# Patch embedding, attention and a two-choice mixture-of-experts feed-forward layer

A Trainium2 kernel in raw Bass, and a series of changes to it. Each change is traced through the code, then its result is given.

The first phases normalise and embed image patches, run attention over pairs of sequences and scatter the normalised token rows into `xg_d`, with `CAP` = 864 rows for each of `NE` = 8 experts. In the last phase `steps` drives five engines through steps -1 to 8: step t prepares expert t + 1, runs the first product of expert t and the second product of expert t - 1. The first product goes through the three PSUM tensors of `f1b` in `NQ` = 12 parts; the second goes through `f2b` in `NB` = 7 row blocks, which become `y1`, are weighted into `y2`, and are added to `out` by indirect scatters. Counting semaphores order the engines, with thresholds computed from the step number `t`, which is a register expression inside the hardware loop. `Chain` keeps on the Python side the count of `mchain` that `choose` waits for.

## The inputs

The reference program's inputs, by name, type and shape:

~~~text
x: float32 [32, 3, 64, 64]
txt: float32 [32, 128, 192]
L0_tok_ln_gamma: float32 [3840]
L0_tok_ln_beta: float32 [3840]
L0_tok_W: float32 [3840, 192]
L0_tok_b: float32 [192]
L0_attn_W_Q: float32 [12, 192, 64]
L0_attn_W_K: float32 [12, 192, 64]
L0_attn_W_V: float32 [12, 192, 64]
L0_attn_W_O: float32 [768, 192]
L0_ffn_Wr: float32 [192, 8]
L0_ffn_w1: float32 [8, 192, 768]
L0_ffn_b1: float32 [8, 768]
L0_ffn_w2: float32 [8, 768, 192]
L0_ffn_b2: float32 [8, 192]
~~~

## The kernel

This version passes the check below. Parts that the changes do not touch are left out, as marked.

~~~python
from contextlib import ExitStack
import concourse.bass as bass
from concourse import mybir
F32 = mybir.dt.float32
F16 = mybir.dt.float16
BF16 = mybir.dt.bfloat16
I32 = mybir.dt.int32
U32 = mybir.dt.uint32
ALU = mybir.AluOpType
ACT = mybir.ActivationFunctionType
X = mybir.AxisListType.X
P = 128
EPS = 1e-5
D = 192
NI, IT, TT = 32, 16, 128
SEQ = IT + TT
TOK = NI * SEQ
H, DH = 12, 64
HD = H * DH
NE, FF = 8, 768
CAP = int(TOK / NE * 1.5)
WC, EC, TC, ROW = D, D + 2, D + 3, D + 4
XP = 18
WS = 64.0
QS = 8.0
RS = 1024.0
NPAIR_A = 2
NPAIR = NPAIR_A + NI // 2
UNITS = 8
KB = [[(0, 0, 128)], [(128, 0, 64), (0, 64, 64)], [(64, 0, 128)]]
BLK = [P] * (CAP // P) + ([CAP % P] if CAP % P else [])
NB = len(BLK)
FB = CAP // P
HALF = CAP // 2
NQ = 12
def head_of(pos):
    g, r = divmod(pos, 3)
    return 6 * (g // 2) + g % 2 + 2 * r
TERMS = [(0, 0, 0), (0, 1, 1), (0, 2, 2), (1, 0, 0), (1, 1, 1)]
def build(nc, x, txt, gam, bet, wemb, bemb, wq, wk, wv, wo, wr, w1, b1, w2, b2, out):
    himg_d = nc.dram_tensor("himg_d", (NI * IT, D), F32, kind="Internal").ap()
    vimg_d = nc.dram_tensor("vimg_d", (NI * IT, 2, HD), F16, kind="Internal").ap()
    xg_d = nc.dram_tensor("xg_d", (NE * CAP, ROW), I32, kind="Internal").ap()
    with ExitStack() as ctx:
        def sb(name, shape, dt, c=ctx):
            return c.enter_context(nc.sbuf_tensor(name, shape, dt))
        def sem(name):
            return ctx.enter_context(nc.semaphore(name))
        def ps(name, shape, dt):
            return ctx.enter_context(nc.psum_tensor(name, shape, dt))
# ... lines 51 to 130 left out
        def load192(eng, dst, src, s):
            n = 0
            for b, parts in enumerate(KB):
                for r, p0, k in parts:
                    eng.dma_start(dst(b, p0, k), src(r, k)).then_inc(s, 16)
                    n += 1
            return n
        SPLITS = [(0, 0), (1, 1), (2, 0), (3, 1)]
        LDW = [16 * 6, 16 * 12, 16 * 6, 16 * (12 + 4)]
        def split_hi(a, n, what, place):
            a.wait_ge(ld_w[n], LDW[n])
            if what < 3:
                a.activation(wqkvh[:, what, 0:HD], stage[:, place, 0:HD], ACT.Copy, scale=QS)
                a.activation(wqkvh[:, what, HD:3 * HD], stage[:, place, HD:3 * HD], ACT.Copy, scale=WS).then_inc(sp_hi, 1)
            else:
                a.activation(wrh[:, :, :], wr32[:, :, :], ACT.Copy, scale=RS)
                a.activation(woh[:, :, :], stage[:, place, 0:6 * D].rearrange("p (c n) -> p c n", n=D),
                             ACT.Copy, scale=WS).then_inc(sp_hi, 1)
        def split_lo(v, n, what, place):
            v.wait_ge(ld_w[n], LDW[n])
            v.wait_ge(sp_hi, n + 1)
            if what < 2:
                v.scalar_tensor_tensor(wqkvl[:, what, 0:HD], stage[:, place, 0:HD], QS, wqkvh[:, what, 0:HD],
                                       ALU.mult, ALU.subtract)
                v.scalar_tensor_tensor(wqkvl[:, what, HD:3 * HD], stage[:, place, HD:3 * HD], WS,
                                       wqkvh[:, what, HD:3 * HD], ALU.mult, ALU.subtract).then_inc(sp_lo, 1)
            elif what == 3:
                v.scalar_tensor_tensor(wrl[:, :, :], wr32[:, 0:2, :], RS, wrh[:, 0:2, :], ALU.mult, ALU.subtract)
                v.scalar_tensor_tensor(wol[:, :, :], stage[:, place, 0:6 * D].rearrange("p (c n) -> p c n", n=D), WS,
                                       woh[:, :, :], ALU.mult, ALU.subtract).then_inc(sp_lo, 1)
        TBANK = [ptp[0][:, :], ptp[1][:, :]] + [b[:, :].bitcast(F16) for b in sps]
        TSIZE = [8, 8, 8, 6]
        def evac_t(eng, w, z, odd):
            for q in range(odd, 4, 2):
                n = TSIZE[q]
                eng.wait_ge(e_tp, 8 * w + 4 * z + q + 1)
                if w and q == odd:
                    eng.wait_ge(e_mm, 2 * (w - 1) + z + 1)
                dst = tte[:, 30 * z + 8 * q:30 * z + 8 * q + n, :]
                src = TBANK[q][:, 0:n * P].rearrange("p (n q) -> p n q", n=n)
                if odd:
                    eng.tensor_copy(dst, src).then_inc(e_td, 1)
                else:
                    eng.activation(dst, src, ACT.Copy).then_inc(e_ta, 1)
        OFF = [(1, 1), (1, 0), (1, 2), (0, 1), (2, 1)]
        with nc.Block() as block:
# ... lines 177 to 228 left out
            def _(g):
# ... lines 230 to 254 left out
                g.iota(iota8[:, :], pattern=[[1, NE]], base=0, channel_multiplier=0,
                       allow_small_or_imprecise_dtypes=True).then_inc(c_set, 1)
                g.iota(zid, pattern=[[P, NB], [1, 1]], base=TOK, channel_multiplier=1).then_inc(c_set, 1)
                g.wait_ge(c_set, 21)
                g.affine_select(out=seli[:, :], in_=seli[:, :], compare_op=ALU.is_ge, fill=0.0, base=0,
# ... lines 260 to 264 left out
                def weights(a):
                    if a == 0:
                        g.wait_ge(ld_gm, 16)
                        g.tensor_scalar(gm64[:, :], gm[:, :, :].rearrange("p a f -> p (a f)"), WS, None, ALU.mult).then_inc(e_wg, 1)
                        g.wait_ge(e_wg, 1)
                    g.wait_ge(ld_we[a], 16)
                    g.tensor_tensor(wg[:, 15 * a:15 * a + 15, :], wst[:, a, :, :],
                                    gm64[:, 15 * a:15 * a + 15].unsqueeze(2).broadcast_to((P, 15, D)), ALU.mult).then_inc(e_wg, 1)
                def scale(w):
                    g.wait_ge(e_var, w + 1)
                    g.tensor_tensor(ers[:, w:w + 1], eve[:, w:w + 1], halfc[:, 0:1], ALU.pow).then_inc(e_rs, 1)
                    g.wait_ge(e_rs, 2 * w + 1)
                    g.tensor_tensor(enm[:, w:w + 1], eng[:, w:w + 1], ers[:, w:w + 1], ALU.mult).then_inc(e_rs, 1)
                weights(0)
                scale(0)
# ... lines 280 to 289 left out
            def _(a):
                def window(w):
                    if w:
                        a.wait_ge(e_lo, w)
                        a.wait_ge(e_hi, w)
                    a.wait_ge(e_rs, 2 * w + 2)
                    rows_ = pad[:, :, :, 16 * w:16 * w + 16].rearrange("p c r w -> p (c r) w")
                    shifted = bass.AP(tensor=rows_.tensor, offset=rows_.offset, ap=[rows_.ap[0], [1, 3], rows_.ap[1], rows_.ap[2]])
                    a.activation(nx[:, :, :, :], shifted, ACT.Identity, bias=enm[:, w:w + 1], scale=ers[:, w:w + 1]).then_inc(e_nx, 1)
                    if w >= 2:
                        a.wait_ge(e_tp, 8 * (w - 1))
                    a.activation(nxh[:, w % 2].rearrange("p s (r c) -> p s r c", c=16), shifted, ACT.Identity,
                                 bias=enm[:, w:w + 1], scale=ers[:, w:w + 1]).then_inc(e_hi, 1)
                def weights(h):
                    a.wait_ge(e_wg, 2 + h)
                    a.activation(weh[:, 15 * h:15 * h + 15, :], wg[:, 15 * h:15 * h + 15, :], ACT.Copy).then_inc(e_wh, 1)
                weights(0)
                window(0)
# ... lines 308 to 315 left out
            def _(v):
# ... lines 317 to 323 left out
                def stats(w):
                    for s, (r0, c0) in enumerate(OFF):
                        for c in range(3):
                            last = v.bn_stats(est[:, w, 3 * s + c, :],
                                              pad[:, c, r0:r0 + 16, c0 + 16 * w:c0 + 16 * w + 16])
                    last.then_inc(ec, 1)
                    v.wait_ge(ec, 5 + 2 * w)
                    v.bn_aggr(emv[:, w, :], est[:, w, :, :].rearrange("p a b -> p (a b)")).then_inc(ec, 1)
                    v.wait_ge(ec, 6 + 2 * w)
                    v.tensor_scalar(eng[:, w:w + 1], emv[:, w, 0:1], -1.0, None, ALU.mult)
                    v.tensor_scalar(eve[:, w:w + 1], emv[:, w, 1:2], EPS, None, ALU.add).then_inc(e_var, 1)
                def weights(h):
                    v.wait_ge(e_wh, h + 1)
                    v.tensor_tensor(wel[:, 15 * h:15 * h + 15, :], wg[:, 15 * h:15 * h + 15, :],
                                    weh[:, 15 * h:15 * h + 15, :], ALU.subtract).then_inc(e_wl, 1)
                def out_of_psum(w):
                    v.wait_ge(e_mm, 2 * w + 2)
                    v.wait_ge(e_cb, 1)
                    v.scalar_tensor_tensor(him[:, w, :], ops[:, 0:D], 1.0 / WS, cb[:, :], ALU.mult, ALU.add).then_inc(e_him, 1)
                stats(0)
                stats(1)
# ... lines 345 to 383 left out
                def products(w, z):
                    pe.wait_ge(e_ta, 4 * w + 2 * z + 2)
                    pe.wait_ge(e_td, 4 * w + 2 * z + 2)
                    if z == 0 and w:
                        pe.wait_ge(e_him, w)
                    for n in range(30):
                        mm = pe.matmul(ops[:, 0:D], tte[:, 30 * z + n, :], weh[:, n, :], start=z == 0 and n == 0, stop=z == 1 and n == 29)
                        if z == 0:
                            mm = pe.matmul(ops[:, 0:D], tte[:, n, :], wel[:, n, :], start=False, stop=False)
                    mm.then_inc(e_mm, 1)
# ... lines 394 to 481 left out
        S = {n: sem(n) for n in names}
        names = "mchain w1d w2d b2d xld sel gtp gte w1hd w1ld w2hd w2ld f1d gld hhd hld f2d y1d y2d add".split()
        S.update({n: sem("m_" + n) for n in names})
        def load_w1(sp, n, place):
            wait(sp, "w1d", 16 * 4 * n)
            for b, parts in enumerate(KB):
                for r, p0, k in parts:
                    sp.dma_start(stage[p0:p0 + k, place, b * FF:(b + 1) * FF],
                                 w1[bass.ds(n, 1), r:r + k, :].rearrange("o r n -> (o r) n")).then_inc(S["w1d"], 16)
        def w1_hi(a, n, place, b):
            wait(a, "w1d", 16 * 4 * (n + 1))
            wait(a, "f1d", NQ * (n - 1))
            a.activation(w1h[:, place, b, :], stage[:, place, b * FF:(b + 1) * FF], ACT.Copy, scale=WS).then_inc(S["w1hd"], 1)
        def w1_lo(v, n, place, b):
            wait(v, "w1hd", 3 * n + b + 1)
            v.scalar_tensor_tensor(w1l[:, place, b, :], stage[:, place, b * FF:(b + 1) * FF], WS,
                                   w1h[:, place, b, :], ALU.mult, ALU.subtract).then_inc(S["w1ld"], 1)
        def isb(p):
            return not isinstance(p, int) or p >= NPAIR_A
        def wait(eng, name, v):
            if isinstance(v, int) and v <= 0:
                return
            eng.wait_ge(S[name], v)
            if eng is nc.sync and not isinstance(v, int):
                fixed(eng)
        def fixed(eng):
            eng.nop(nofuse=True)
        class Chain:
            def __init__(self, name):
                self.name, self.n = name, 0
            def done(self, ins):
                ins.then_inc(S[self.name], 1)
                self.n = self.n + 1
                return ins
            def here(self, eng):
                eng.wait_ge(S[self.name], self.n)
        SLOTS = 11
        LAG_T, LAG_V = 2, 3
        LO_EARLY = {1: 0, 2: 1, 3: 2, 4: 3, 6: 5, 7: 6, 8: 7, 9: 8}
        LO_LATE = {4: 4, 9: 9}
        SEND = {8: [(0, 0), (0, 1)], 9: [(1, 0)], 10: [(1, 1)]}
        def unit(u):
            return u // 4, u % 4
# ... lines 525 to 546 left out
            def transpose_x(p):
                wait(pe, "x16r", p + 1)
                wait(pe, "pjl", 10 * pp + 9)
                for j in range(2):
                    for b in range(3):
                        mm = pe.transpose(pjh[0][:, (3 * j + b) * P:(3 * j + b + 1) * P],
                                          x16[:, apar, j, b * P:(b + 1) * P], ident[:, :])
                mm.then_inc(S["xtp"], 1)
# ... lines 555 to 669 left out
        def step_dve(v, ch, s, par, pre, pro, attn, post, place):
            pp, pa, pq, pr = s, s - 1, s - 2, s - 3
            apar = 1 - par
            def norm(b):
                j, hb = divmod(b, 2)
                wait(v, "pvd", 8 * pa + 2 * b + 2)
                wait(v, "exd", 8 * pa + 2 * b + 2)
                wait(v, "asl", 4 * pa + b - 1)
                wait(v, "ond", 4 * pa + b)
                v.reciprocal(ri[:, :], rs[:, j, 2 * hb:2 * hb + 2, :].rearrange("p g r -> p (g r)")).then_inc(S["rid"], 1)
                wait(v, "rid", 4 * pa + b + 1)
                v.tensor_tensor(a32[:, b % 2, :, :], ops[:, 0:384].rearrange("p (h d) -> p h d", h=6),
                                ri[:, :].unsqueeze(2).broadcast_to((P, 6, DH)), ALU.mult).then_inc(S["ond"], 1)
            def proj_lo(n):
                wait(v, "pjh", 10 * pp + n + 1)
                bank = pj[n % 2]
                if n < 6:
                    v.scalar_tensor_tensor(qk[:, par, 1, n, :, :, IT:SEQ], bank[:, :].rearrange("p (t j c) -> p t j c", t=2, j=2),
                                           1.0 / WS, qk[:, par, 0, n, :, :, IT:SEQ], ALU.mult, ALU.subtract).then_inc(S["pjl"], 1)
                else:
                    j, hf = divmod(n - 6, 2)
                    v.scalar_tensor_tensor(v16[:, par, j, 1, hf * 384:(hf + 1) * 384], bank[:, 0:384], 1.0 / WS,
                                           v16[:, par, j, 0, hf * 384:(hf + 1) * 384], ALU.mult, ALU.subtract).then_inc(S["pjl"], 1)
            if isinstance(s, int) and s == 2:
                wait(v, "init", 1)
            for k in range(SLOTS + 1):
                if attn and k < UNITS:
# ... lines 697 to 699 left out
                    v.tensor_reduce(nm[:, k % 2, :], sps[k % 2][:, 0:3 * SEQ].rearrange("p (r c) -> p r c", r=3)[:, :, lo:SEQ],
                                    X, ALU.max, negate=True).then_inc(S["mxd"], 1)
                if attn and k >= 5 and k % 2 == 1:
                    norm((k - 5) // 2)
# ... lines 704 to 742 left out
        def evac_pt(f, pa, u):
            n = 7 if isb(pa) else 6
            return f(pt[:, u % 2, 0:n, :], ptp[u % 2][:, 0:n * P].rearrange("p (n c) -> p n c", n=n))
        def post_dve(v, ch, k, p):
# ... lines 747 to 749 left out
            if k == 5:
# ... lines 751 to 754 left out
                v.scalar_tensor_tensor(h1[:, :, :], po[:, 0:2 * D].rearrange("p (j n) -> p j n", j=2), 1.0 / WS, hres[:, PAR[0], :, :],
                                       ALU.mult, ALU.add).then_inc(S["h1d"], 1)
                wait(v, "h1d", p + 1)
                for j in range(2):
# ... lines 759 to 765 left out
            if k == 9:
                wait(v, "rtd", p + 1)
                v.tensor_scalar(lg[:, :, :], po[:, 0:2 * NE].rearrange("p (j e) -> p j e", j=2), 1.0 / RS, None, ALU.mult).then_inc(S["lgd"], 1)
            if k == 10:
                wait(v, "lgd", p + 1)
# ... lines 771 to 780 left out
        def place_dve(v, ch, p, k):
            B = isb(p)
# ... lines 783 to 881 left out
        def send_image(g, t, kk):
            g.indirect_dma_start(xg_d, bass.IndirectOffsetOnAxis(ap=slia[:, t, kk:kk + 1], axis=0), rimg[:, t, :], None,
                                 bounds_check=NE * CAP - 1, oob_is_err=False).then_inc(S["dspi"], 16)
        PAR = [0]
        def step_act(a, s, par, pre, pro, attn, post, place):
            pp, pa, pq = s, s - 1, s - 2
            for k in range(SLOTS + 1):
# ... lines 889 to 899 left out
                if pre and isb(s + 1) and k == 9:
# ... lines 901 to 903 left out
                    for j in range(2):
                        a.activation(qk[:, 1 - par, :, :, 1, j, 0:IT], kimg[:, :, :, bass.ds((2 * (s + 1 - NPAIR_A) + j) * IT, IT)],
                                     ACT.Copy).then_inc(S["kic"], 1)
                if pre and k == 10:
                    wait(a, "xtp", s + 2)
                    a.activation(xt[:, 1 - par, :, :].rearrange("p b (j c) -> p j b c", j=2),
                                 pjh[0][:, 0:6 * P].rearrange("p (j b c) -> p j b c", j=2, b=3), ACT.Copy).then_inc(S["xte"], 1)
                if pro and k < 10:
                    n = k
# ... lines 913 to 921 left out
                    if k < 6:
                        a.activation(qk[:, par, 0, n, :, :, IT:SEQ], bank[:, :].rearrange("p (t j c) -> p t j c", t=2, j=2),
                                     ACT.Copy, scale=1.0 / WS).then_inc(S["pjh"], 1)
                    else:
                        j, hf = divmod(k - 6, 2)
                        a.activation(v16[:, par, j, 0, hf * 384:(hf + 1) * 384], bank[:, 0:384], ACT.Copy,
                                     scale=1.0 / WS).then_inc(S["pjh"], 1)
                if attn and LAG_T <= k < LAG_T + UNITS and k % 2 == 1:
                    u = k - LAG_T
                    wait(a, "ptd", 8 * pa + u + 1)
                    wait(a, "pvd", 8 * pa + u - 1)
                    evac_pt(lambda o, i: a.activation(o, i, ACT.Copy), pa, u).then_inc(S["pta"], 1)
                if attn and k >= 5 and k % 2 == 1:
                    b = (k - 5) // 2
# ... lines 936 to 939 left out
                    a.activation(a16[:, 1 - par, j, 0, hb * 384:(hb + 1) * 384].rearrange("p (h d) -> p h d", h=6),
                                 a32[:, b % 2, :, :], ACT.Copy).then_inc(S["ash"], 1)
                if pre and k == 5:
                    wait(a, "xna", 2 * (s + 1) + 2)
                    wait(a, "xtp", s)
                    a.activation(x16[:, 1 - par, :, 0:D], xn[:, :, :], ACT.Copy).then_inc(S["xnh"], 1)
                if post:
                    p = pq
                    if k in (0, 2):
                        wait(a, "atp", 4 * p + k + 1)
                        a.activation(at[:, k // 2, 0, :, :], poh[:, 0:6 * P].rearrange("p (c q) -> p c q", c=6), ACT.Copy).then_inc(S["ata"], 1)
                    if k == 6:
                        wait(a, "l2n", 2 * p + 2)
                        if isb(p):
                            wait(a, "dsp", 64 * (p - 3))
                        a.activation(x2_of(p)[:, :, 0:D], xn2[:, :, :], ACT.Copy).then_inc(S["l2h"], 1)
                    if k == 8:
                        wait(a, "x2p", p + 1)
                        a.activation(x2t[:, :, :].rearrange("p b (j c) -> p j b c", j=2),
                                     poh[:, 0:6 * P].rearrange("p (j b c) -> p j b c", j=2, b=3), ACT.Copy).then_inc(S["x2e"], 1)
                    if k == 11:
                        wait(a, "dld", p + 1)
                        a.activation(exr[:, :, :], dl[:, :, :], ACT.Exp).then_inc(S["erd"], 1)
        def inv_std(g, c, rstd_, mv_, var, name, p):
            wait(g, var, 2 * p + 2)
            fixed(g)
            c.done(g.tensor_scalar(rstd_, mv_[:, :, 1], EPS, None, ALU.add))
            c.here(g)
            g.tensor_tensor(rstd_, rstd_, halfc[:, 0:2], ALU.pow).then_inc(S[name], 1)
        def scaled(v, h_, mv_, rstd_, xn_, p, inv, split, name):
            wait(v, inv, p + 1)
            wait(v, split, p)
            fixed(v)
            for j in range(2):
                v.tensor_scalar(xn_[:, j, :], h_[:, j, :], mv_[:, j, 0:1], rstd_[:, j:j + 1], ALU.subtract, ALU.mult).then_inc(S[name], 1)
        def x2_of(p):
            return (rows[:, PAR[0], :, 0:D] if isb(p) else rimg[:, 2 * p:2 * p + 2, 0:D]).bitcast(F16)
        def step_pool(g, c, s, par, pre, pro, attn, post, place):
# ... lines 978 to 989 left out
            def split_a(b):
                j, hb = divmod(b, 2)
                wait(g, "ash", 4 * pa + b + 1)
                dst = [a16[:, apar, j, z, hb * 384:(hb + 1) * 384].rearrange("p (h d) -> p h d", h=6) for z in range(2)]
                g.tensor_tensor(dst[1], a32[:, b % 2, :, :], dst[0], ALU.subtract).then_inc(S["asl"], 1)
            for k in range(SLOTS + 1):
# ... lines 996 to 1011 left out
                if place and isb(pr) and k in SEND:
                    for j, kk in SEND[k]:
# ... lines 1014 to 1016 left out
                        g.indirect_dma_start(xg_d, bass.IndirectOffsetOnAxis(ap=sli[:, j, kk:kk + 1], axis=0),
                                             rows[:, apar, j, :], None, bounds_check=NE * CAP - 1, oob_is_err=False).then_inc(S["dsp"], 16)
                if attn and k >= 5 and k % 2 == 1:
                    split_a((k - 5) // 2)
# ... lines 1021 to 1028 left out
        def h_of(p):
            if isb(p):
                return txt[bass.ds(2 * (p - 2), 2)].rearrange("t p n -> p t n")
            return himg_d[256 * p:256 * (p + 1)].rearrange("(t p) n -> p t n", t=2)
# ... lines 1033 to 1075 left out
        def stages(s):
            return dict(pre=0 <= s + 1 < NPAIR, pro=0 <= s < NPAIR, attn=0 <= s - 1 < NPAIR, post=0 <= s - 2 < NPAIR,
                        place=0 <= s - 3 < NPAIR)
        def run(eng, f, chain=None):
            for s in range(-1, LOOP0):
                n0 = chain.n if chain else 0
                PAR[0] = s % 2
                f(s, s % 2, stages(s))
            per = chain.n - n0 if chain else 0
            base = chain.n if chain else 0
            with eng.Fori(0, (LOOP1 - LOOP0) // 2) as i:
                for h in range(2):
                    if chain:
                        chain.n = (i * 2 + h) * per + base
                    PAR[0] = (LOOP0 + h) % 2
                    f(i * 2 + (LOOP0 + h), PAR[0], dict(pre=True, pro=True, attn=True, post=True, place=True))
            if chain:
                chain.n = base + per * (LOOP1 - LOOP0)
            for s in range(LOOP1, NPAIR + 3):
                PAR[0] = s % 2
                f(s, s % 2, stages(s))
        with nc.Block() as block:
            @block.sync
            def _(sp):
                run(sp, lambda s, par, st: step_sp(sp, s, par, **st))
                sp.wait_ge(S["outd"], 32 * NPAIR)
            @block.gpsimd
            def _(g):
                c = Chain("pchain")
                run(g, lambda s, par, st: step_pool(g, c, s, par, **st), c)
                g.wait_ge(S["sldi"], 2)
                for kk in range(2):
                    send_image(g, 3, kk)
                g.wait_ge(S["dsp"], 64 * (NPAIR - NPAIR_A))
                g.wait_ge(S["dspi"], 16 * 8)
            @block.scalar
            def _(a):
                run(a, lambda s, par, st: step_act(a, s, par, **st))
                for b in range(3):
                    w1_hi(a, 0, 0, b)
            @block.vector
            def _(v):
                ch = Chain("chain")
                run(v, lambda s, par, st: step_dve(v, ch, s, par, **st), ch)
                place_images(v, ch, 3, 4)
                for b in range(2):
                    w1_lo(v, 0, 0, b)
            @block.tensor
            def _(pe):
                run(pe, lambda s, par, st: step_pe(pe, s, par, **st))
        att.close()
        xg = sb("xg", [P, 2, NB, ROW], I32)
        xgt = sb("xgt", [P, 2, 3, CAP], F16)
        wsel = sb("wsel", [P, 2, 3, NB], F32)
        tok = sb("tok", [P, 2, NB, 1], I32)
        w2h = sb("w2h", [P, 2, 6, D], F16)
        w2l = sb("w2l", [P, 2, 6, D], F16)
        b2s = sb("b2s", [P, 2, D], F32)
        g32 = sb("g32", [P, 2, HALF], F32)
        h16 = sb("h16", [P, 2, 2, 6, CAP], F16)
        y1 = sb("y1", [P, 4, D], F32)
        y2 = sb("y2", [P, 2, NB, D], F32)
        f1b = [pj[0], pj[1], ops]
        f2b = [po[:, :], ptp[0][:, :].bitcast(F32)]
        xtb = [b[:, :].bitcast(F16) for b in sps]
        NX = (NB + 1) // 2
        F2AT = {0: 0, 2: 1, 4: 2, 6: 3, 8: 4, 9: 5, 11: 6}
        Y2AT = {1: 0, 3: 1, 5: 2, 7: 3, 9: 4, 10: 5}
        PREP0 = 7
        def m_sp(sp, t, par, prep, one, two):
            if prep:
                n, place = t + 1, 1 - par
                e = bass.ds(n, 1)
                if one:
                    wait(sp, "w1hd", 3 * (n - 1))
                    wait(sp, "w1ld", 2 * (n - 1))
                    load_w1(sp, n, place)
                wait(sp, "xld", 32 * n)
                wait(sp, "gtp", NX * (n - 1))
                wait(sp, "sel", 4 * (n - 1))
                sp.dma_start(xg[:, place, 0:FB, :], xg_d[bass.ds(n * CAP, FB * P), :].rearrange("(b p) n -> p b n", p=P)).then_inc(S["xld"], 16)
                sp.dma_start(xg[0:CAP - FB * P, place, FB, :], xg_d[bass.ds(n * CAP + FB * P, CAP - FB * P), :]).then_inc(S["xld"], 16)
                wait(sp, "w2d", 16 * n)
                wait(sp, "w2hd", 2 * (n - 1))
                wait(sp, "w2ld", 2 * (n - 1))
                sp.dma_start(stage[:, place, 3 * FF:].rearrange("p (c n) -> p c n", n=D),
                             w2[e].rearrange("o (c p) n -> p (o c) n", p=P)).then_inc(S["w2d"], 16)
                wait(sp, "b2d", 16 * n)
                wait(sp, "y1d", NB * (n - 1))
                sp.dma_start(b2s[:, place, :], b2[e].broadcast_to((P, D))).then_inc(S["b2d"], 16)
        def m_pe(pe, t, par, prep, one, two):
            def rows_t(q):
                if q == 0:
                    wait(pe, "xld", 32 * (t + 2))
                wait(pe, "gte", NX * (t + 1) + q - 1)
                for b in range(2 * q, min(2 * q + 2, NB)):
                    for c in range(3):
                        o = xtb[q % 2][:, ((b % 2) * 3 + c) * P:((b % 2) * 3 + c) * P + BLK[b]]
                        mm = pe.transpose(o, xg[0:BLK[b], 1 - par, b, c * DH:(c + 1) * DH].bitcast(F16), ident[0:BLK[b], 0:BLK[b]])
                mm.then_inc(S["gtp"], 1)
            if one:
                wait(pe, "w1hd", 3 * (t + 1))
                wait(pe, "w1ld", 2 * (t + 1))
                wait(pe, "gte", NX * (t + 1))
            for q in range(NQ):
                if one:
                    m, hf = divmod(q, 2)
                    wait(pe, "gld", NQ * t + q - 2)
                    for n, (w, b, e) in enumerate(TERMS):
                        mm = pe.matmul(f1b[q % 3][:, 0:HALF], (w1h, w1l)[w][:, par, b, m * P:(m + 1) * P],
                                       xgt[:, par, e, hf * HALF:(hf + 1) * HALF], start=n == 0, stop=n == 4)
                    mm.then_inc(S["f1d"], 1)
                if two and q in F2AT:
                    u, tt, pr = F2AT[q], t - 1, 1 - par
                    if u == 0:
                        wait(pe, "hld", NQ * (tt + 1))
                        wait(pe, "w2hd", 2 * (tt + 1))
                        wait(pe, "w2ld", 2 * (tt + 1))
                    wait(pe, "y1d", NB * tt + u - (1 if u else 0))
                    n = 0
                    for c in range(6):
                        for z, w in ((0, w2h), (0, w2l), (1, w2h)):
                            mm = pe.matmul(f2b[u % 2][0:BLK[u], 0:D], h16[:, pr, z, c, u * P:u * P + BLK[u]], w[:, pr, c, :],
                                           start=n == 0, stop=n == 17)
                            n += 1
                    mm.then_inc(S["f2d"], 1)
                if prep and PREP0 <= q < PREP0 + NX:
                    rows_t(q - PREP0)
        def m_act(a, t, par, prep, one, two):
            def weigh(u):
                n = BLK[u]
                wait(a, "y1d", NB * (t - 1) + u + 1)
                if u == 0:
                    wait(a, "sel", 4 * t)
                    wait(a, "add", 16 * NB * (t - 2))
                    fixed(a)
                a.activation(y2[0:n, 1 - par, u, :], y1[0:n, u % 4, :], ACT.Copy, scale=wsel[0:n, 1 - par, 2, u:u + 1]).then_inc(S["y2d"], 1)
            for q in range(NQ):
                if one:
                    m, hf = divmod(q, 2)
                    wait(a, "f1d", NQ * t + q + 1)
                    wait(a, "hld", NQ * t + q - 1)
                    fixed(a)
                    a.activation(g32[:, q % 2, :], f1b[q % 3][:, 0:HALF], ACT.Gelu, bias=b1t[:, bass.ds(t * 6 + m, 1)],
                                 scale=1.0 / WS).then_inc(S["gld"], 1)
                    if q == 0:
                        wait(a, "f2d", NB * (t - 1))
                    wait(a, "gld", NQ * t + q + 1)
                    a.activation(h16[:, par, 0, m, hf * HALF:(hf + 1) * HALF], g32[:, q % 2, :], ACT.Copy).then_inc(S["hhd"], 1)
                if one and q in (1, 2):
                    c = 3 * (q - 1)
                    wait(a, "w2d", 16 * (t + 1))
                    wait(a, "f2d", NB * (t - 1))
                    a.activation(w2h[:, par, c:c + 3, :], stage[:, par, 3 * FF + c * D:3 * FF + (c + 3) * D]
                                 .rearrange("p (c n) -> p c n", n=D), ACT.Copy, scale=WS).then_inc(S["w2hd"], 1)
                if two and q in Y2AT:
                    weigh(Y2AT[q])
                if prep and one and q in (4, 5, 6):
                    w1_hi(a, t + 1, 1 - par, q - 4)
            if two:
                weigh(NB - 1)
        def m_dve(v, ch, t, par, prep, one, two):
            def rows_e(q):
                wait(v, "gtp", NX * (t + 1) + q + 1)
                for b in range(2 * q, min(2 * q + 2, NB)):
                    i = v.tensor_copy(xgt[:, 1 - par, :, b * P:b * P + BLK[b]],
                                      xtb[q % 2][:, (b % 2) * 3 * P:((b % 2) * 3 + 3) * P].rearrange("p (c n) -> p c n", c=3)[:, :, 0:BLK[b]])
                i.then_inc(S["gte"], 1)
            def choose():
                wait(v, "xld", 32 * (t + 1))
                wait(v, "add", 16 * NB * (t - 1))
                x_ = xg[:, par]
                wt = [x_[:, :, WC + z].bitcast(F32) for z in range(2)]
                fixed(v)
                parts = [(slice(0, P), slice(0, FB)), (slice(0, CAP - FB * P), slice(FB, NB))]
                for r, b in parts:
                    for z, op in ((0, ALU.is_equal), (1, ALU.not_equal)):
                        ch.done(v.scalar_tensor_tensor(wsel[r, par, z, b], x_[r, b, EC].bitcast(F32), iota8[r, bass.ds(t, 1)],
                                                       wt[z][r, b], op, ALU.mult))
                    v.tensor_copy(tok[r, par, b, 0], x_[r, b, TC]).then_inc(S["sel"], 1)
                ch.here(v)
                for r, b in parts:
                    v.tensor_tensor(wsel[r, par, 2, b], wsel[r, par, 0, b], wsel[r, par, 1, b], ALU.add).then_inc(S["sel"], 1)
            def second(u):
                tt, n = t - 1, BLK[u]
                wait(v, "f2d", NB * tt + u + 1)
                wait(v, "y2d", NB * tt + (u - 3 if u >= 4 else min(u - 2, 0)))
                if u == 0:
                    wait(v, "b2d", 16 * (tt + 1))
                v.scalar_tensor_tensor(y1[0:n, u % 4, :], f2b[u % 2][0:n, 0:D], 1.0 / WS, b2s[0:n, 1 - par, :], ALU.mult,
                                       ALU.add).then_inc(S["y1d"], 1)
            if prep and not one:
                for q in range(NX):
                    rows_e(q)
            for q in range(NQ):
                if one:
                    m, hf = divmod(q, 2)
                    wait(v, "hhd", NQ * t + q + 1)
                    c = slice(hf * HALF, (hf + 1) * HALF)
                    v.tensor_tensor(h16[:, par, 1, m, c], g32[:, q % 2, :], h16[:, par, 0, m, c], ALU.subtract).then_inc(S["hld"], 1)
                if one and q in (2, 3):
                    c = 3 * (q - 2)
                    wait(v, "w2hd", 2 * t + q - 1)
                    v.scalar_tensor_tensor(w2l[:, par, c:c + 3, :], stage[:, par, 3 * FF + c * D:3 * FF + (c + 3) * D]
                                           .rearrange("p (c n) -> p c n", n=D), WS, w2h[:, par, c:c + 3, :], ALU.mult,
                                           ALU.subtract).then_inc(S["w2ld"], 1)
                if prep and one and q in (5, 6):
                    w1_lo(v, t + 1, 1 - par, q - 5)
                if one and q == 4:
                    choose()
                if two and q - 1 in F2AT:
                    second(F2AT[q - 1])
                if prep and one and PREP0 <= q < PREP0 + NX:
                    rows_e(q - PREP0)
            if two:
                second(NB - 1)
        def m_pool(g, t, par, prep, one, two):
            if two:
                tt = t - 1
                for u, n in enumerate(BLK):
                    if u == 0:
                        wait(g, "sel", 4 * (tt + 1))
                        wait(g, "add", 16 * NB * tt)
                    wait(g, "y2d", NB * tt + u + 1)
                    fixed(g)
                    g.indirect_dma_start(out, bass.IndirectOffsetOnAxis(ap=tok[0:n, 1 - par, u, :], axis=0),
                                         y2[0:n, 1 - par, u, :], None, compute_op=ALU.add).then_inc(S["add"], 16)
        def steps(eng, f, chain=None):
            f(-1, 1, True, False, False)
            f(0, 0, True, True, False)
            f(1, 1, True, True, True)
            n0 = chain.n if chain else 0
            f(2, 0, True, True, True)
            base = chain.n if chain else 0
            per = base - n0
            with eng.Fori(0, NE // 2 - 2) as i:
                for h in range(2):
                    if chain:
                        chain.n = (i * 2 + h) * per + base
                    f(i * 2 + (3 + h), 1 - h, True, True, True)
            if chain:
                chain.n = base + per * (NE - 4)
            f(NE - 1, 1, False, True, True)
            f(NE, 0, False, False, True)
        with nc.Block() as block:
            @block.sync
            def _(sp):
                steps(sp, lambda *a: m_sp(sp, *a))
                sp.wait_ge(S["add"], 16 * NB * NE)
            @block.gpsimd
            def _(g):
                steps(g, lambda *a: m_pool(g, *a))
            @block.scalar
            def _(a):
                steps(a, lambda *b: m_act(a, *b))
            @block.vector
            def _(v):
                ch = Chain("mchain")
                steps(v, lambda *a: m_dve(v, ch, *a), ch)
            @block.tensor
            def _(pe):
                steps(pe, lambda *a: m_pe(pe, *a))
INS = ["x", "txt", "L0_tok_ln_gamma", "L0_tok_ln_beta", "L0_tok_W", "L0_tok_b", "L0_attn_W_Q", "L0_attn_W_K", "L0_attn_W_V",
       "L0_attn_W_O", "L0_ffn_Wr", "L0_ffn_w1", "L0_ffn_b1", "L0_ffn_w2", "L0_ffn_b2"]
def kernel(**inputs):
    import numpy as np
    import concourse.bacc as bacc
    from concourse.bass_utils import run_bass_kernel_spmd
    nc = bacc.Bacc("TRN2", target_bir_lowering=False, num_devices=1)
    arrays, args = {}, []
    for name in INS:
        a = np.ascontiguousarray(inputs[name])
        arrays[f"in_{name}"] = a
        args.append(nc.dram_tensor(f"in_{name}", a.shape, mybir.dt.from_np(a.dtype), kind="ExternalInput").ap())
    out = nc.dram_tensor("out", (TOK + CAP, D), F32, kind="ExternalOutput").ap()
    build(nc, *args, out)
# ... lines 1352 to 1354 left out
~~~

## The check

Each version is built for the chip and then run in the instruction-level simulator with its race detector on. The run must end, and the outputs must be finite and agree with the reference within bounds. A version can fail by a data race (a PSUM bank conflict among them), a semaphore race, a deadlock, NaN or inf, wrong values, a read of memory that it has not written, or a refusal by the build. The simulator fills memory that was never written with NaN and refuses most reads of bytes that still belong to an earlier tile.

## Change 1, to the kernel above

~~~diff
--- before.py
+++ after.py
@@ -1134,13 +1134,12 @@
         g32 = sb("g32", [P, 2, HALF], F32)
         h16 = sb("h16", [P, 2, 2, 6, CAP], F16)
         y1 = sb("y1", [P, 4, D], F32)
-        y2 = sb("y2", [P, 2, NB, D], F32)
+        y2 = sb("y2", [P, NB, D], F32)
         f1b = [pj[0], pj[1], ops]
         f2b = [po[:, :], ptp[0][:, :].bitcast(F32)]
         xtb = [b[:, :].bitcast(F16) for b in sps]
         NX = (NB + 1) // 2
         F2AT = {0: 0, 2: 1, 4: 2, 6: 3, 8: 4, 9: 5, 11: 6}
-        Y2AT = {1: 0, 3: 1, 5: 2, 7: 3, 9: 4, 10: 5}
         PREP0 = 7
         def m_sp(sp, t, par, prep, one, two):
             if prep:
@@ -1228,12 +1227,15 @@
                     wait(a, "f2d", NB * (t - 1))
                     a.activation(w2h[:, par, c:c + 3, :], stage[:, par, 3 * FF + c * D:3 * FF + (c + 3) * D]
                                  .rearrange("p (c n) -> p c n", n=D), ACT.Copy, scale=WS).then_inc(S["w2hd"], 1)
-                if two and q in Y2AT:
-                    weigh(Y2AT[q])
+                if two and not one and q < NB:
+                    u, n = q, BLK[q]
+                    wait(a, "y1d", NB * (t - 1) + u + 1)
+                    if u == 0:
+                        wait(a, "sel", 4 * t)
+                        wait(a, "add", 16 * NB * (t - 1))
+                    a.activation(y2[0:n, u, :], y1[0:n, u % 4, :], ACT.Copy, scale=wsel[0:n, 1 - par, 2, u:u + 1]).then_inc(S["y2d"], 1)
                 if prep and one and q in (4, 5, 6):
                     w1_hi(a, t + 1, 1 - par, q - 4)
-            if two:
-                weigh(NB - 1)
         def m_dve(v, ch, t, par, prep, one, two):
             def rows_e(q):
                 wait(v, "gtp", NX * (t + 1) + q + 1)
@@ -1293,28 +1295,32 @@
             if two:
                 tt = t - 1
                 for u, n in enumerate(BLK):
+                    wait(g, "y1d", NB * tt + u + 1)
                     if u == 0:
                         wait(g, "sel", 4 * (tt + 1))
                         wait(g, "add", 16 * NB * tt)
+                    fixed(g)
+                    if one:
+                        g.tensor_scalar(y2[0:n, u, :], y1[0:n, u % 4, :], wsel[0:n, 1 - par, 2, u:u + 1], None, ALU.mult).then_inc(S["y2d"], 1)
                     wait(g, "y2d", NB * tt + u + 1)
                     fixed(g)
                     g.indirect_dma_start(out, bass.IndirectOffsetOnAxis(ap=tok[0:n, 1 - par, u, :], axis=0),
-                                         y2[0:n, 1 - par, u, :], None, compute_op=ALU.add).then_inc(S["add"], 16)
+                                         y2[0:n, u, :], None, compute_op=ALU.add).then_inc(S["add"], 16)
         def steps(eng, f, chain=None):
             f(-1, 1, True, False, False)
             f(0, 0, True, True, False)
+            n0 = chain.n if chain else 0
             f(1, 1, True, True, True)
-            n0 = chain.n if chain else 0
-            f(2, 0, True, True, True)
             base = chain.n if chain else 0
             per = base - n0
             with eng.Fori(0, NE // 2 - 2) as i:
                 for h in range(2):
                     if chain:
                         chain.n = (i * 2 + h) * per + base
-                    f(i * 2 + (3 + h), 1 - h, True, True, True)
+                    f(i * 2 + (2 + h), h, True, True, True)
             if chain:
                 chain.n = base + per * (NE - 4)
+            f(NE - 2, 0, True, True, True)
             f(NE - 1, 1, False, True, True)
             f(NE, 0, False, False, True)
         with nc.Block() as block:
~~~

The change gives `y2` a single copy, moves the weighting from the scalar engine to `m_pool` except in the last step, and starts the loop at step 2. Two things are to be checked: whether each write of `y2` follows the landing of the previous expert's scatters that read it, and whether `y2d`, raised by two engines, still counts blocks in order for `second` and the scatters.

Block u of `y2` is written by `m_pool` in steps 1 to 7 and by the scalar engine in step 8. At u = 0 `m_pool` waits for `add` at `16 * NB * tt`, 112 per earlier expert, which is everything issued so far, so every scatter that read `y2` has landed. Later blocks of one expert are disjoint. In step 8 the scalar engine waits for 16 * 7 * 7 = 784, all scatters of experts 0 to 6. The single copy is safe.

`m_pool` raises `y2d` 49 times in steps 1 to 7. The scalar engine's first increment follows `add` 784, and each scatter counted there was issued after its own `y2d` wait, so the 49 precede the fiftieth. `second` waits for 7 * tt + 1, 2, 3 at u = 4, 5, 6, when blocks 0, 1, 2 have left `y1`; u = 0, 1, 2 wait for the previous expert's blocks 4, 5, 6. Scatter u waits for its own block.

Steps 2 to 5 loop and 6 follows, each once; `base` 8 and `per` 4 match `mchain`.

Verdict: it passes the check.

Result: the version passed the check.

## Change 2, on top of change 1

This one passes the check and is taken as given; a later change starts from it.

~~~diff
--- before.py
+++ after.py
@@ -1140,6 +1140,7 @@
         xtb = [b[:, :].bitcast(F16) for b in sps]
         NX = (NB + 1) // 2
         F2AT = {0: 0, 2: 1, 4: 2, 6: 3, 8: 4, 9: 5, 11: 6}
+        Y2AT = {1: 0, 3: 1, 5: 2, 7: 3, 9: 4, 10: 5}
         PREP0 = 7
         def m_sp(sp, t, par, prep, one, two):
             if prep:
@@ -1201,14 +1202,6 @@
                 if prep and PREP0 <= q < PREP0 + NX:
                     rows_t(q - PREP0)
         def m_act(a, t, par, prep, one, two):
-            def weigh(u):
-                n = BLK[u]
-                wait(a, "y1d", NB * (t - 1) + u + 1)
-                if u == 0:
-                    wait(a, "sel", 4 * t)
-                    wait(a, "add", 16 * NB * (t - 2))
-                    fixed(a)
-                a.activation(y2[0:n, 1 - par, u, :], y1[0:n, u % 4, :], ACT.Copy, scale=wsel[0:n, 1 - par, 2, u:u + 1]).then_inc(S["y2d"], 1)
             for q in range(NQ):
                 if one:
                     m, hf = divmod(q, 2)
~~~

## Change 3, to the kernel above

~~~diff
--- before.py
+++ after.py
@@ -1207,7 +1207,7 @@
                 wait(a, "y1d", NB * (t - 1) + u + 1)
                 if u == 0:
                     wait(a, "sel", 4 * t)
-                    wait(a, "add", 16 * NB * (t - 2))
+                    wait(a, "add", 16 * NB * (t - 2) + 16)
                     fixed(a)
                 a.activation(y2[0:n, 1 - par, u, :], y1[0:n, u % 4, :], ACT.Copy, scale=wsel[0:n, 1 - par, 2, u:u + 1]).then_inc(S["y2d"], 1)
             for q in range(NQ):
@@ -1303,18 +1303,18 @@
         def steps(eng, f, chain=None):
             f(-1, 1, True, False, False)
             f(0, 0, True, True, False)
+            n0 = chain.n if chain else 0
             f(1, 1, True, True, True)
-            n0 = chain.n if chain else 0
-            f(2, 0, True, True, True)
             base = chain.n if chain else 0
             per = base - n0
             with eng.Fori(0, NE // 2 - 2) as i:
                 for h in range(2):
                     if chain:
                         chain.n = (i * 2 + h) * per + base
-                    f(i * 2 + (3 + h), 1 - h, True, True, True)
+                    f(i * 2 + (2 + h), h, True, True, True)
             if chain:
                 chain.n = base + per * (NE - 4)
+            f(NE - 2, 0, True, True, True)
             f(NE - 1, 1, False, True, True)
             f(NE, 0, False, False, True)
         with nc.Block() as block:
~~~

The change raises the `add` threshold in `weigh` by 16 and moves step 2 into the loop of `steps`, with step `NE - 2` called after it. Two things are to be checked: whether an `add` count reached with several scatters in flight still proves that the older readers of that `y2` half have landed, and whether `per`, now measured over step 1, equals each loop step's `mchain` increments.

`weigh(0)` of step t overwrites the `y2` half last read by expert t - 3. Its threshold is now 112 * (t - 2) + 16: skipped at step 1, where it is -96, and 16 in the loop's first step, t = 2. Only expert 0's seven scatters have been issued by then. `m_pool` puts no wait on `add` between them, and the `y2d` counts they need, 1 to 7, are all raised by the scalar engine in step 1. All seven may be outstanding together, each adding its 16 as its own data lands. A count of 16 can therefore come from the first or from any later one up to the seventh, and names none of them.

The older readers are covered all the same: `m_pool` starts an expert only after `add` reaches `16 * NB * tt`, and at step 2 half 1 has had no reader. A chip would not be harmed; the rule broken is the check's.

Each `choose` adds 4 to `mchain`: `n0` is 4, `base` 8, `per` 4, and step 6 starts from 24, the true count. This place holds, so the semaphore race on `add` decides.

Verdict: it fails with a semaphore race.

Result: the version failed with a semaphore race.

~~~text
SemaphoreRace: Activation (I-11367) waits for semaphore $208 m_add >= 16, which can be met by Pool (I-10855) (incremented it to 16) and also by Pool (I-10885) (incremented it to 112): on hardware the wait may pass after either.
~~~

## Change 4, to the kernel above

~~~diff
--- before.py
+++ after.py
@@ -1303,18 +1303,18 @@
         def steps(eng, f, chain=None):
             f(-1, 1, True, False, False)
             f(0, 0, True, True, False)
+            n0 = chain.n if chain else 0
             f(1, 1, True, True, True)
-            n0 = chain.n if chain else 0
-            f(2, 0, True, True, True)
             base = chain.n if chain else 0
             per = base - n0
             with eng.Fori(0, NE // 2 - 2) as i:
                 for h in range(2):
                     if chain:
                         chain.n = (i * 2 + h) * per + base
-                    f(i * 2 + (3 + h), 1 - h, True, True, True)
+                    f(i * 2 + (2 + h), h, True, True, True)
             if chain:
                 chain.n = base + per * (NE - 4)
+            f(NE - 2, 0, True, True, True)
             f(NE - 1, 1, False, True, True)
             f(NE, 0, False, False, True)
         with nc.Block() as block:
~~~

The change moves step 2 into the loop of `steps`, calls step `NE - 2` after the loop and measures `per` over step 1. Two things are to be checked: whether thresholds computed from `t` are valid in the loop's first step, including `16 * NB * (t - 2)` on `add` in `weigh`, and whether `base` and `per` give `choose` the right `mchain` count in every step.

In the loop `t` is an expression, so `wait` passes even a zero threshold on to `wait_ge`. The first loop step has t = 2. There `weigh` asks `add` for 16 * 7 * 0 = 0, met at once. It writes `y2` half 1 for expert 1, the first use of that half, so no scatter has to be awaited. At t = 3 it asks for 112, all seven scatters of expert 0, which read half 0. The other subtractions stay positive at t = 2: `gld` 22 and `hld` 23 at q = 0, `f2d` 7, `y2d` 5 in `second(0)`, and `add` 112 in `choose`.

The calls are -1, 0, 1, then 2 to 5 in two trips of two, then 6, 7, 8, each once, and `h` equals the step's parity.

Each `choose` makes four `ch.done` calls. Step 0 brings `n0` to 4 and step 1 brings `base` to 8, so `per` is 4. Step 2 starts from 8, step 5 from 20, and after the loop `base + per * (NE - 4)` = 24 is what steps 0 to 5 have raised. Every `ch.here` waits for its own four increments.

Verdict: it passes the check.

Result: the version passed the check.

## Change 5, to the kernel above

~~~diff
--- before.py
+++ after.py
@@ -1207,7 +1207,7 @@
                 wait(a, "y1d", NB * (t - 1) + u + 1)
                 if u == 0:
                     wait(a, "sel", 4 * t)
-                    wait(a, "add", 16 * NB * (t - 2))
+                    wait(a, "add", 16 * NB * (t - 2) + 16)
                     fixed(a)
                 a.activation(y2[0:n, 1 - par, u, :], y1[0:n, u % 4, :], ACT.Copy, scale=wsel[0:n, 1 - par, 2, u:u + 1]).then_inc(S["y2d"], 1)
             for q in range(NQ):
~~~

The change raises by 16 the count of `add` for which `weigh` waits before the first block of an expert. Two things are to be checked: whether the additional scatter is issued by `m_pool` without depending on the `weigh` that waits for it, and whether the new count, reached while several scatters share `add`, proves that the `y2` half to be overwritten is no longer read.

The new threshold is 112 * (t - 2) + 16. At step 1 it is -96 and `wait` returns; at step 2 it is 16. The needed scatter belongs to expert t - 2 and is issued by `m_pool` in step t - 1, after a `y2d` count that step t - 1's own `weigh` raised. It does not depend on the waiting `weigh`, so there is no deadlock.

At step 2 the count lies inside expert 0's batch. By then `weigh(NB - 1)` of step 1 has raised `y2d` to 7, so `m_pool` may have issued all seven scatters, which take `add` from 0 to 112 with no `add` wait between them. By the Trainium skill's page "DMA: Bandwidth & Descriptors", one DMA's early engine completions can fill another's count on a shared semaphore. The wait for 16 can pass on the first scatter or on the seventh, which is a semaphore race.

The half itself is safe on a chip: step 2 writes half 1, not read before, and later batches start only after `add` reaches `16 * NB * tt`. The check's rule alone is broken, at the first `weigh` that really waits on `add`.

Verdict: it fails with a semaphore race.

Result: the version failed with a semaphore race.

~~~text
SemaphoreRace: Activation (I-11328) waits for semaphore $208 m_add >= 16, which can be met by Pool (I-10855) (incremented it to 16) and also by Pool (I-10885) (incremented it to 112): on hardware the wait may pass after either.
~~~

## Change 6, on top of change 2

~~~diff
--- before.py
+++ after.py
@@ -1140,7 +1140,6 @@
         xtb = [b[:, :].bitcast(F16) for b in sps]
         NX = (NB + 1) // 2
         F2AT = {0: 0, 2: 1, 4: 2, 6: 3, 8: 4, 9: 5, 11: 6}
-        Y2AT = {1: 0, 3: 1, 5: 2, 7: 3, 9: 4, 10: 5}
         PREP0 = 7
         def m_sp(sp, t, par, prep, one, two):
             if prep:
@@ -1288,7 +1287,6 @@
             if two:
                 tt = t - 1
                 for u, n in enumerate(BLK):
-                    wait(g, "y1d", NB * tt + u + 1)
                     if u == 0:
                         wait(g, "sel", 4 * (tt + 1))
                         wait(g, "add", 16 * NB * tt)
~~~

The change removes the table `Y2AT` and the wait on `y1d` at the head of the block loop in `m_pool`. Two things are to be checked: whether the remaining waits order `m_pool`'s `tensor_scalar` read of each `y1` block after `second` writes it, and whether in the last step the wait on `y2d` alone orders each scatter after the scalar engine's write of `y2`.

`second` writes `y1` on the vector engine, and `m_pool` reads it with `tensor_scalar` in steps 1 to 7. At step 1, `tt` = 0 and u = 0, the waits left before that read are `sel` 4 and `add` 0; the latter is an int that `wait` skips. `sel` reaches 4 in `choose` of step 0, at q = 4. `second(0)` comes only in step 1, at q = 1, after the rest of step 0 on that engine. `m_pool` does nothing in steps -1 and 0, so it reads `y1[0:n, 0, :]` as soon as `choose` has finished. The later `y2d` wait is met by this same `tensor_scalar` and orders nothing before it.

`y1` is allocated after `att.close()`, and `second` is its only writer, so the first read finds bytes never written as `y1`. A chip would weight and scatter stale data.

In step 8 `one` is false and `m_pool` does not read `y1`. The scalar engine waits for `y1d` itself and raises `y2d` to 50 through 56, one for each scatter, so that place holds. The read in step 1 comes first and is refused.

Verdict: it reads memory that it has not written, or goes out of bounds.

Result: the version read memory that it had not written, or went out of bounds.

~~~text
RuntimeError: Attempt to read data for sbuf tensor y1 (id: 128) accessed memory that's potentially conflicting with
  - vi (line 46, 
~~~
